# A change to a kernel

A Trainium2 kernel in Tile. Each change is traced through the code before it is run; then its result is given, and at the end why.

## The inputs

The reference program's inputs, by name, type and shape:

~~~text
x: float32 [2, 128, 64, 64]
L0_conv_gn_w: float32 [128]
L0_conv_gn_b: float32 [128]
L0_conv_w_qkv: float32 [384, 128]
L0_conv_b_qkv: float32 [384]
L0_conv_w_proj: float32 [128, 128]
L0_conv_b_proj: float32 [128]
L1_ffn_sigma: float32 [16]
L1_ffn_phi: float32 [4096, 16]
L1_ffn_M_u: float32 [4, 3, 128, 128]
L1_ffn_M_phi_plus: float32 [4, 16, 128, 128]
L1_ffn_M_phi_minus: float32 [4, 16, 128, 128]
L1_ffn_log_weights: float32 [4]
L1_ffn_gumbel: float32 [4]
~~~

## The kernel

This version passes the check below. Parts that the changes do not touch are left out, as marked.

~~~python
from contextlib import ExitStack
import numpy as np
import concourse.bacc as bacc
import concourse.bass as bass
import concourse.tile as tile
from concourse import mybir
from concourse._compat import with_exitstack
from concourse.bass_utils import run_bass_kernel_spmd
from concourse.masks import make_identity
F32 = mybir.dt.float32
F16 = mybir.dt.float16
BF16 = mybir.dt.bfloat16
AF = mybir.ActivationFunctionType
ALU = mybir.AluOpType
AX = mybir.AxisListType
P = 128
B, C, HH, WW = 2, 128, 64, 64
L = HH * WW
NH = 4
CH = C // NH
NT = L // P
NQ = L // 512
HALF = L // 2
GT = 3
BESIDE, DONE = (1, 5, 9), (2, 4, 6, 8)
NJ = HALF // P
NG = 32
NK = 16
NU = 3
NBR = 4
NI = 32
BP = NI // 2
NF = P
NW = NF // 4
NDI = 2 * BP - 1
TROW = NDI * NK
DROWS = 2 * BP + 1
WC = 4
NCH = NW // WC
QK_SCALE = 256.0
SCORE_SCALE = QK_SCALE**-2
MAX_SCORE = 9.5
NV = 3
SHIFT2 = 64.0
@with_exitstack
def conv_attn_hybrid(ctx: ExitStack, tc: tile.TileContext, io):
    nc = tc.nc
    const = ctx.enter_context(tc.tile_pool(name="const", bufs=1))
    dram = ctx.enter_context(tc.tile_pool(name="dram", bufs=1, space=bass.MemoryType.DRAM))
    ident = const.tile([P, P], F32, name="ident")
    make_identity(nc, ident)
    gmat = const.tile([P, P], F32, name="gmat")
    nc.sync.dma_start(gmat, io["gmat"])
    gnw = const.tile([P, 2], F32, name="gnw")
    nc.sync.dma_start(gnw, io["gn"])
    bp = const.tile([P, C], F32, name="bp")
    nc.gpsimd.dma_start(bp, io["bp"].partition_broadcast(P))
    neg_half = const.tile([P, NT], F32, name="neg_half")
    nc.gpsimd.memset(neg_half, -0.5)
    nshift = const.tile([P, 1], F32, name="nshift")
    nc.gpsimd.memset(nshift, -SHIFT2)
    bound = const.tile([1, B, NH], F32, name="bound")
    def rstd_of(out, var, scale, eps, n):
        nc.vector.tensor_scalar(out, var, scale, eps, ALU.mult, ALU.add)
        nc.gpsimd.tensor_tensor(out, out, neg_half[:, :n], ALU.pow)
    def pool(stack, name, bufs=1, **kw):
        return stack.enter_context(tc.tile_pool(name=name, bufs=bufs, reuse_waits="tile", **kw))
    def banks(stack):
        psum = pool(stack, "psum", 2, space=bass.MemoryType.PSUM)
        return psum, lambda name: psum.tile([P, 512], F32, tag="ms", name=name)
    def chain(*parts):
        for p in parts:
            yield from p
    def group_norm(b, bank, p1, px):
        xi = px.tile([P, L], F32, tag="a", name=f"xi{b}")
        xn = px.tile([P, L], F32, tag="b", name=f"xn{b}")
        st = p1.tile([P, NQ, 6], F32, tag="gst", name=f"gst{b}")
        yield xn
        for i in range(NQ):
            cols = bass.ts(i, 512)
            (nc.sync if i % 2 else nc.gpsimd).dma_start(xi[:, cols], io["x"][b][:, cols])
        for i in range(NQ):
            nc.vector.bn_stats(st[:, i, :], xi[:, bass.ts(i, 512)])
        mv = p1.tile([P, 2], F32, tag="gmv", name=f"gmv{b}")
        nc.vector.bn_aggr(mv, st)
        yield
        yield
        pm = bank(f"gn_mean{b}")
        nc.tensor.matmul(pm[:, 0:1], gmat, mv[:, 0:1], start=True, stop=True)
        g = p1.tile([P, 6], F32, tag="gg", name=f"gg{b}")
        mean, dev, var, rstd, sc, bi = (g[:, i : i + 1] for i in range(6))
        nc.vector.tensor_copy(mean, pm[:, 0:1])
        nc.vector.tensor_tensor(dev, mv[:, 0:1], mean, ALU.subtract)
        nc.vector.tensor_tensor(dev, dev, dev, ALU.mult)
        nc.vector.tensor_tensor(var, dev, mv[:, 1:2], ALU.add)
        yield
        pv = bank(f"gn_var{b}")
        nc.tensor.matmul(pv[:, 0:1], gmat, var, start=True, stop=True)
        n = float(NG * L)
        rstd_of(rstd, pv[:, 0:1], n / (n - 1.0), 1e-6, 1)
        nc.vector.tensor_tensor(sc, rstd, gnw[:, 0:1], ALU.mult)
        nc.vector.tensor_tensor(bi, mean, sc, ALU.mult)
        nc.vector.tensor_tensor(bi, gnw[:, 1:2], bi, ALU.subtract)
        xb = xi.rearrange("p (j i) -> p i j", i=NI)
        for i in range(NQ):
            nc.vector.tensor_scalar(
                xn[:, bass.ts(i, 512)].rearrange("p (i j) -> p i j", j=P),
                xb[:, 4 * i : 4 * i + 4, :],
                sc,
                bi,
                ALU.mult,
                ALU.add,
            )
        yield
    def to_tokens(b, tok, xn, bank):
        for i in range(NQ):
            pt = bank(f"xT{b}_{i}").rearrange("p (t c) -> p t c", c=C)
            for t in range(4):
                nc.tensor.transpose(pt[:, t, :], xn[:, bass.ts(4 * i + t, P)], ident)
            nc.vector.tensor_tensor(
                tok[b][:, 4 * i : 4 * i + 4, :],
                pt,
                bp.unsqueeze(1).to_broadcast([P, 4, C]),
                ALU.add,
            )
            yield
    def layer0(tok, px, beside_last):
        with ExitStack() as l0:
            p1 = pool(l0, "l0_1")
            p2 = pool(l0, "l0_2", 2)
            psum = pool(l0, "l0_psum", 2, space=bass.MemoryType.PSUM)
            def bank(name):
                return psum.tile([P, 512], F32, tag="ms", name=name, bufs=1)
            running = False
            def product(*args, **kw):
                i = nc.tensor.matmul(*args, **kw)
                if running:
                    tc.keep_in_program_order(i)
            wqk = p1.tile([P, 2, P], F32, name="wqk")
            nc.scalar.dma_start(wqk, io["wqk"])
            bqk = p1.tile([P, 2, 2], F32, name="bqk")
            nc.scalar.dma_start(bqk, io["bqk"])
            wv = p1.tile([P, C], F32, name="wv")
            nc.scalar.dma_start(wv, io["wv"])
            bv = p1.tile([P, C], F32, name="bv")
            nc.gpsimd.dma_start(bv, io["bv"].partition_broadcast(P))
            wp = p1.tile([P, C], F32, name="wp")
            nc.scalar.dma_start(wp, io["wpT"])
            heads = p1.tile([P, 2], F32, name="heads")
            nc.scalar.dma_start(heads, io["heads"])
            def prepare(b, pr, xn):
                u = f"{b}_{pr}"
                qs = p2.tile([P, 2, L], F16, tag="qs", name=f"qs{u}")
                ks = p2.tile([P, 2, L], F16, tag="ks", name=f"ks{u}")
                v = p2.tile([P, NT, 2, NV * CH + 1], BF16, tag="v", name=f"v{u}")
                size = p2.tile([P, NQ], F32, tag="size", name=f"size{u}")
                def rotate(i, hi, lo):
                    cols = bass.ts(i, 512)
                    tab = p2.tile([P, 2, 512], F32, tag="tab", name=f"tab{u}_{i}")
                    nc.gpsimd.dma_start(tab, io["rot"][pr][:, :, cols])
                    pa = bank(f"pa{u}_{i}")
                    product(pa, wqk[:, pr, :], xn[:, cols], start=True, stop=True)
                    t1 = p2.tile([P, 512], F32, tag="t1", name=f"t1{u}_{i}", bufs=1)
                    nc.vector.stream_shuffle(t1, pa, [c ^ 1 for c in range(32)])
                    t0 = p2.tile([P, 512], F32, tag="t0", name=f"t0{u}_{i}", bufs=1)
                    for part, t in enumerate((pa, t1)):
                        nc.vector.scalar_tensor_tensor(
                            (t0, t1)[part], t, bqk[:, pr, part : part + 1], tab[:, part, :], ALU.add, ALU.mult
                        )
                    nc.vector.tensor_tensor(t0, t0, t1, ALU.add)
                    nc.vector.tensor_reduce(
                        size[:, i : i + 1], t0, AX.X, ALU.max, apply_absolute_value=True
                    )
                    (nc.scalar.copy if (b, pr) == (0, 0) else nc.vector.tensor_copy)(hi, t0)
                    nc.vector.tensor_tensor(lo, t0, hi, ALU.subtract)
                    yield
                def values(i):
                    pv = bank(f"pv{u}_{i}")[:, : 2 * 2 * CH].rearrange("p (t g c) -> p t g c", g=2, c=CH)
                    for t in range(2):
                        product(
                            pv[:, t, :, :],
                            xn[:, bass.ts(2 * i + t, P)],
                            wv[:, 2 * CH * pr : 2 * CH * pr + 2 * CH],
                            start=True,
                            stop=True,
                        )
                    bvb = bv[:, 2 * CH * pr : 2 * CH * pr + 2 * CH].rearrange("p (g c) -> p g c", g=2)
                    left = p2.tile([P, 2, 2, CH], F32, tag="left", name=f"left{u}_{i}", bufs=1)
                    nc.vector.tensor_tensor(left, pv, bvb.unsqueeze(1).to_broadcast([P, 2, 2, CH]), ALU.add)
                    for n in range(NV):
                        dst = v[:, 2 * i : 2 * i + 2, :, CH * n : CH * n + CH]
                        nc.vector.tensor_copy(dst, left)
                        if n + 1 < NV:
                            nc.vector.tensor_tensor(left, left, dst, ALU.subtract)
                    yield
                def steps():
                    nc.gpsimd.memset(v[:, :, :, NV * CH :], 1.0)
                    for i2 in range(NQ // 2):
                        term = [
                            p2.tile([P, 1024], F16, tag=f"term{n}", name=f"term{n}{u}_{i2}") for n in range(2)
                        ]
                        for h in range(2):
                            yield from rotate(2 * i2 + h, *(x[:, bass.ts(h, 512)] for x in term))
                        for s, stack in enumerate((qs, ks)):
                            for g in range(2):
                                for r in range(4):
                                    src = term[r // 2 if s else r % 2]
                                    at = 64 * s + CH * g
                                    nc.sync.dma_start(
                                        stack[CH * r : CH * r + CH, g, bass.ts(i2, 1024)],
                                        src[at : at + CH, :],
                                    )
                        for h in range(4):
                            yield from values(4 * i2 + h)
                    top = p2.tile([P, 1], F32, tag="top", name=f"top{u}")
                    nc.vector.reduce_max(top, size, axis=AX.X)
                    keys = p2.tile([64, 1], F32, tag="keys", name=f"keys{u}")
                    nc.sync.dma_start(keys, top[64:, :])
                    yield
                    nc.vector.tensor_tensor(keys, keys, top[:64, :], ALU.mult)
                    yield
                    pk = bank(f"bound{u}")
                    nc.tensor.matmul(pk[0:1, 0:2], keys, heads[:64, :], start=True, stop=True)
                    nc.vector.tensor_copy(bound[:, b, 2 * pr : 2 * pr + 2], pk[0:1, 0:2])
                    yield
                return qs, ks, v, steps()
            ao = [None, None]
            def divide(b, h, c, accs):
                u = f"{b}_{h}_{c}"
                if h == 0 and c == 0:
                    ao[b] = p1.tile([P, L], F32, tag="ao", name=f"ao{b}")
                rows = slice(CH * h, CH * h + CH)
                own = ao[b][rows, bass.ts(c, 1024)]
                terms = [accs[CH * n : CH * n + CH, :] for n in range(NV)]
                rec = p2.tile([CH, 1024 // CH], F32, tag="rec", name=f"rec{u}")
                nc.sync.dma_start(rec, accs[NV * CH :, :].rearrange("o (r s) -> o r s", r=CH))
                nc.vector.tensor_tensor(own, terms[0], terms[1], ALU.add)
                yield
                nc.vector.tensor_tensor(own, own, terms[2], ALU.add)
                nc.vector.reciprocal(rec, rec)
                back = dram.tile([CH, 1024 // CH], F32, tag="rec", name=f"back{u}", bufs=4)
                nc.sync.dma_start(back, rec)
                yield
                times = accs[:CH, :]
                nc.sync.dma_start(times, back.rearrange("r s -> (r s)").partition_broadcast(CH))
                yield
                nc.vector.tensor_tensor(own, own, times, ALU.mult)
                yield
            def project(b, c):
                for i in range(4 * c, 4 * c + 4):
                    po = bank(f"po{b}_{i}")[:, : 2 * C].rearrange("p (t c) -> p t c", c=C)
                    for t in range(2):
                        product(po[:, t, :], ao[b][:, bass.ts(2 * i + t, P)], wp, start=True, stop=True)
                    dst = tok[b][:, 2 * i : 2 * i + 2, :]
                    nc.vector.tensor_tensor(dst, po, dst, ALU.add)
                    yield
            done = iter(())
            units = [(b, pr) for b in range(B) for pr in range(2)]
            norm = group_norm(0, bank, p1, px)
            xn = next(norm)
            for _ in norm:
                pass
            qs, ks, v, steps = prepare(0, 0, xn)
            for _ in steps:
                pass
            beside = to_tokens(0, tok, xn, bank)
            pending = []
            accs = None
            def weigh(acc, g, tiles, v, e):
                for n, t in enumerate(tiles):
                    product(
                        acc[: NV * CH + 1, :], v[:, t, g, :], e[:, n, :], start=(t == 0), stop=(t == NT - 1)
                    )
            def close(b, h, i, acc):
                nonlocal done, accs
                c, half = divmod(i, 2)
                if half == 0:
                    accs = p2.tile([NV * CH + 1, 1024], F32, tag="accs", name=f"accs{b}_{h}_{c}", bufs=1)
                nc.vector.tensor_copy(accs[:, bass.ts(half, 512)], acc[: NV * CH + 1, :])
                if half:
                    done = chain(done, divide(b, h, c, accs), project(b, c) if h == NH - 1 else ())
            def late():
                work, end = pending.pop(0)
                weigh(*work)
                if end is not None:
                    close(*end)
            running = True
            groups = [range(t, min(t + GT, NT)) for t in range(0, NT, GT)]
            for n, (b, pr) in enumerate(units):
                if n + 1 < len(units):
                    nxt = units[n + 1]
                    if nxt[1] == 0:
                        norm = group_norm(nxt[0], bank, p1, px)
                        xn = next(norm)
                        after = prepare(*nxt, xn)
                        beside = chain(beside, norm, after[3])
                    else:
                        after = prepare(*nxt, xn)
                        beside = chain(beside, after[3])
                else:
                    beside = beside_last(bank)
                for g in range(2):
                    for i in range(NQ):
                        acc = psum.tile([P, 512], F32, tag="acc", name=f"acc{b}_{pr}_{g}_{i}", bufs=1)
                        for m, tiles in enumerate(groups):
                            ps = psum.tile([P, GT, 512], F32, tag="st", name=f"s{b}_{pr}_{g}_{i}_{m}")
                            for k, t in enumerate(tiles):
                                product(
                                    ps[:, k, :],
                                    ks[:, g, bass.ts(t, P)],
                                    qs[:, g, bass.ts(i, 512)],
                                    start=True,
                                    stop=True,
                                )
                            e = p2.tile([P, GT, 512], F16, tag="e", name=f"e{b}_{pr}_{g}_{i}_{m}", bufs=3)
                            own = slice(0, len(tiles))
                            nc.scalar.activation(e[:, own, :], ps[:, own, :], AF.Exp, scale=SCORE_SCALE)
                            if len(pending) == 2:
                                late()
                            end = (b, 2 * pr + g, i, acc) if m + 1 == len(groups) else None
                            pending.append(((acc, g, tiles, v, e), end))
                            if m in BESIDE:
                                next(beside, None)
                            elif m in DONE:
                                next(done, None)
                if n + 1 < len(units):
                    for _ in beside:
                        pass
                    qs, ks, v, _ = after
                    beside = to_tokens(nxt[0], tok, xn, bank) if nxt[1] == 0 else iter(())
            while pending:
                late()
            for _ in chain(done, beside):
                pass
    def layer0_any(tok, px, beside_last):
        with ExitStack() as l0:
            psum, bank = banks(l0)
            p1 = pool(l0, "l0_1")
            p2 = pool(l0, "l0_2", 2)
            p3 = pool(l0, "l0_3", 3)
            def pair_bank(name):
                return psum.tile([P, 2, 512], F32, tag="st", name=name)
            def acc_bank(name):
                return psum.tile([P, 2, 512], F32, tag="acc", name=name, bufs=1)[:, 0, :]
            wqk = p1.tile([P, 2, 2, 2, P], F32, name="wqk")
            nc.scalar.dma_start(wqk, io["wqk_any"])
            bqk = p1.tile([P, 2, 2, 2], F32, name="bqk")
            nc.scalar.dma_start(bqk, io["bqk_any"])
            wv = p1.tile([P, C], F32, name="wv")
            nc.scalar.dma_start(wv, io["wv"])
            wp = p1.tile([2 * CH, 2, C], F32, name="wp")
            nc.scalar.dma_start(wp, io["wp"])
            bv = p1.tile([P, C], F32, name="bv")
            nc.gpsimd.dma_start(bv, io["bv"].partition_broadcast(P))
            ones = p1.tile([P, CH], F32, name="ones")
            nc.gpsimd.memset(ones, 1.0)
            def normed(b):
                steps = group_norm(b, bank, p1, px)
                xn = next(steps)
                for _ in steps:
                    pass
                for _ in to_tokens(b, tok, xn, bank):
                    pass
                return xn
            qz = [p1.tile([P, L], F32, name=f"qz{g}") for g in range(2)]
            for q in qz:
                nc.gpsimd.memset(q, 0.0)
            def keys_values(b, pr, xi):
                u = f"{b}_{pr}"
                k = p2.tile([P, L], F32, tag="k", name=f"k{u}")
                v = p2.tile([P, NT, 2, CH + 1], F32, tag="v", name=f"v{u}")
                def steps():
                    for i in range(NQ):
                        cols = bass.ts(i, 512)
                        t1, pa, tab = rotary_parts(b, pr, 1, i, xi)
                        nc.vector.scalar_tensor_tensor(
                            k[:, cols], pa, bqk[:, 1, pr, 0:1], tab[:, 0, :], ALU.add, ALU.mult
                        )
                        nc.gpsimd.tensor_tensor(k[:, cols], k[:, cols], t1, ALU.add)
                        yield
                    nc.gpsimd.memset(v[:, :, :, CH:], 1.0)
                    bvb = bv[:, 64 * pr : 64 * pr + 64].rearrange("p (g c) -> p g c", g=2)
                    for i in range(NT // 8):
                        pv = bank(f"pv{u}_{i}").rearrange("p (t g c) -> p t g c", g=2, c=CH)
                        for t in range(8):
                            nc.tensor.matmul(
                                pv[:, t, :, :],
                                xi[:, bass.ts(8 * i + t, P)],
                                wv[:, 64 * pr : 64 * pr + 64],
                                start=True,
                                stop=True,
                            )
                        nc.vector.tensor_tensor(
                            v[:, 8 * i : 8 * i + 8, :, 0:CH],
                            pv,
                            bvb.unsqueeze(1).to_broadcast([P, 8, 2, CH]),
                            ALU.add,
                        )
                        yield
                return k, v, steps()
            def rotary_parts(b, pr, s, i, xi):
                u = f"{b}_{pr}_{s}_{i}"
                cols = bass.ts(i, 512)
                tab = p2.tile([P, 2, 512], F32, tag="tab", name=f"tab{u}")
# ... lines 405 to 409 left out
                t1 = p2.tile([P, 512], F32, tag="t1", name=f"t1{u}")
# ... lines 411 to 413 left out
                return t1, pa, tab
            def queries(b, pr, i, xi):
                cols = bass.ts(i, 512)
                t1, pa, tab = rotary_parts(b, pr, 0, i, xi)
                for g in range(2):
                    rows = slice(64 * g, 64 * g + CH)
                    dst = qz[g][rows, cols]
                    nc.vector.scalar_tensor_tensor(
                        dst, pa[rows, :], bqk[rows, 0, pr, 0:1], tab[rows, 0, :], ALU.add, ALU.mult
                    )
                    nc.gpsimd.tensor_tensor(dst, dst, t1[rows, :], ALU.add)
                    nc.gpsimd.memset(qz[g][64 * g + CH : 64 * g + CH + 1, cols], 0.0)
            def row_maxima(b, pr, k):
                u = f"{b}_{pr}"
                part = p2.tile([P, 2, NT, NQ], F32, tag="part", name=f"part{u}")
# ... lines 429 to 436 left out
                neg = p2.tile([P, 2, NT], F32, tag="neg", name=f"neg{u}")
# ... lines 438 to 440 left out
                negT = p2.tile([2 * NT, P], F32, tag="negT", name=f"negT{u}")
# ... lines 442 to 448 left out
            def attend(b, pr, k, v, chunk_read, beside):
                u = f"{b}_{pr}"
                def finish(i, accs):
                    back = bank(f"rec{u}_{i}")
                    ao = p2.tile([2 * CH, 512], F32, tag="ao", name=f"ao{u}_{i}")
# ... lines 454 to 463 left out
                def weigh(acc, t, e):
                    for g in range(2):
                        nc.tensor.matmul(
                            acc[64 * g : 64 * g + CH + 1, :],
                            v[:, t, g, :],
                            e[:, g, :],
                            start=(t == 0),
                            stop=(t == NT - 1),
                        )
                done = None
                for i in range(NQ):
                    acc = acc_bank(f"acc{u}_{i}")
                    late = None
                    for t in range(NT):
# ... lines 478 to 482 left out
                        e = p3.tile([P, 2, 512], F32, tag="e", name=f"e{u}_{i}_{t}")
# ... lines 484 to 493 left out
                    accs = p2.tile([P, 512], F32, tag="accs", name=f"accs{u}_{i}")
# ... lines 495 to 521 left out
    tables = dram.tile([NF, 2, 2, 2 * TROW], F32, name="tables")
    rows = [dram.tile([2, DROWS, NF, C], F32, name=f"rows{b}") for b in range(B)]
    base = [dram.tile([C, NI, P], F32, name=f"base{b}") for b in range(B)]
    def layer_stats(p, src, u, eps=1e-5):
        mv = p.tile([P, NT, 2], F32, tag="lmv", name=f"lmv{u}", bufs=1)
        rs = p.tile([P, NT], F32, tag="lrs", name=f"lrs{u}", bufs=1)
        yield mv, rs
        for t in range(NT):
            st = p.tile([P, 6], F32, tag="lst", name=f"lst{u}_{t}", bufs=2)
            nc.vector.bn_stats(st, src[:, t, :])
            nc.vector.bn_aggr(mv[:, t, :], st)
            if t % 4 == 3:
                yield
        rstd_of(rs, mv[:, :, 1], 1.0, eps, NT)
        yield
    def normed(dst, src, stats, t):
        mv, rs = stats
        nc.vector.tensor_scalar(dst, src, mv[:, t, 0:1], rs[:, t : t + 1], ALU.subtract, ALU.mult)
    def weighted_sum(dst, src, w):
        nc.vector.tensor_scalar(dst, src[:, 0], w[:, 0:1], None, ALU.mult)
        for i in range(1, NBR):
            nc.vector.scalar_tensor_tensor(dst, src[:, i], w[:, i : i + 1], dst, ALU.mult, ALU.add)
    def network(layer0):
        with ExitStack() as st:
            layers(st, layer0)
    def layers(st, layer0):
        psum_a, right0, right1, right2 = (st.enter_context(ExitStack()) for _ in range(4))
        tok = [None, pool(right0, "tok1", side="right").tile([P, NI, C], F32, name="tok1")]
        tok[0] = pool(right1, "tok0", side="right").tile([P, NI, C], F32, name="tok0")
        px = pool(right2, "px", side="right")
        def normalise(b, p, ytag, yttag, bank):
            y = p.tile([P, NT, C], F32, tag=ytag, name=f"y{b}")
            yT = p.tile([P, L], F32, tag=yttag, name=f"yT{b}")
            def steps():
                stats = layer_stats(p, tok[b], f"a{b}")
                mv = next(stats)
                yield from stats
                for i in range(NQ):
                    for t in range(4 * i, 4 * i + 4):
                        normed(y[:, t, :], tok[b][:, t, :], mv, t)
                    yield
                    pt = bank(f"yT{b}_{i}")
                    for t in range(4):
                        nc.tensor.transpose(pt[:, bass.ts(t, P)], y[:, 4 * i + t, :], ident)
                    nc.vector.tensor_copy(yT[:, bass.ts(i, 512)], pt)
                    yield
            return y, yT, steps()
        ys = [None, None]
        def beside_last(bank):
            *ys[0], steps = normalise(0, px, "a", "b", bank)
            yield from steps
        layer0(tok, px, beside_last)
        psum, bank = banks(psum_a)
        ffw = pool(st, "ffw")
        mx = ffw.tile([P, NK, 2, C], F32, name="mx")
        gw = ffw.tile([P, 2, P], F32, name="gw")
        fw = ffw.tile([P, 4, NF], F32, name="fw")
        nc.sync.dma_start(fw, io["fw"])
        mu = ffw.tile([P, NU, C], F32, name="mu")
        mask = ffw.tile([P, P], F32, name="mask")
        pi = [pool(st, "ff_in0", 2), None]
        def filters(p):
            phi = p.tile([P, 2, TROW], F32, name="phi")
            nc.sync.dma_start(phi, io["phi"])
            yield
            for s in range(2):
                tb = p.tile([P, 2, 2 * TROW], F32, tag="tb", name=f"tb{s}")
# ... lines 589 to 600 left out
        def branch_weights(p):
            lg = p.tile([P, 2, NBR], F32, name="lg")
            nc.gpsimd.dma_start(lg[:, 0, :], io["log_weights"].partition_broadcast(P))
            nc.gpsimd.dma_start(lg[:, 1, :], io["gumbel"].partition_broadcast(P))
            z = p.tile([P, NBR], F32, name="z")
            nc.vector.tensor_tensor(z, lg[:, 0, :], lg[:, 1, :], ALU.add)
            zm = p.tile([P, 1], F32, name="zm")
            nc.vector.tensor_reduce(zm, z, AX.X, ALU.max, negate=True)
            zs = p.tile([P, 1], F32, name="zs")
            soft = p.tile([P, NBR], F32, name="soft")
# ... lines 611 to 613 left out
            sm = p.tile([P, 1], F32, name="sm")
            nc.vector.reduce_max(sm, soft, axis=AX.X)
            top = p.tile([P, NBR], F32, name="top")
            nc.vector.tensor_scalar(top, soft, sm, None, ALU.is_equal)
            free = p.tile([P, NBR], F32, name="free")
# ... lines 619 to 624 left out
            wbr = p.tile([P, NBR], F32, name="wbr")
            nc.vector.tensor_tensor(wbr, top, soft, ALU.subtract)
            nc.vector.tensor_tensor(wbr, wbr, soft, ALU.add)
            ends = p.tile([P, NBR, P], F32, name="ends")
# ... lines 629 to 631 left out
        def matrices(p):
            wbr = branch_weights(p)
            mu_raw = p.tile([P, NBR, NU, C], F32, tag="raw", name="mu_raw")
# ... lines 635 to 638 left out
            sig = p.tile([P, NK], F32, name="sig")
            nc.gpsimd.dma_start(sig, io["sigma"].partition_broadcast(P))
            quarter = p.tile([P, NK], F32, name="quarter")
            nc.gpsimd.memset(quarter, 0.25)
            nc.gpsimd.tensor_tensor(sig, sig, quarter, ALU.pow)
            coef = p.tile([P, NK, NBR], F32, name="coef")
# ... lines 645 to 647 left out
            for k in range(NK):
                raw = p.tile([P, NBR, 2, C], F32, tag="raw", name=f"raw{k}")
# ... lines 650 to 652 left out
                pm = p.tile([P, 2, C], F32, tag="pm", name=f"pm{k}")
# ... lines 654 to 657 left out
        def attend(b, p, y, yT, beside):
            den = p.tile([P, NT, NQ], F32, tag="den", name=f"den{b}")
            oT = p.tile([P, NQ, 512], F32, tag="oT", name=f"oT{b}")
            def scores(j, i, e, h):
                ps = psum.tile([P, 2, 512], F32, tag="st", name=f"y{b}_{j}_{i}_{h}")
                for q in range(2):
                    t = 4 * j + 2 * h + q
                    nc.tensor.matmul(
                        ps[:, q, :], yT[:, bass.ts(t, P)], yT[:, bass.ts(i, 512)], start=True, stop=True
                    )
                for q in range(2):
                    t = 4 * j + 2 * h + q
                    nc.scalar.activation(
                        e[:, 2 * h + q, :], ps[:, q, :], AF.Exp, bias=nshift, accum_out=den[:, t, i : i + 1]
                    )
            def turn(j, i, e, u):
                pt = bank(f"eT{b}_{j}_{i}_{u}")
                for t in range(4):
                    nc.tensor.transpose(pt[:, bass.ts(t, P)], e[:, t, bass.ts(u, P)], ident)
                eT = p.tile([P, 512], F32, tag="eT", name=f"eT{b}_{j}_{i}_{u}", bufs=5)
                nc.scalar.activation(eT, pt, AF.Copy, accum_out=den[:, 4 * i + u, j : j + 1])
                return eT
            def weigh(acc, first, es, start, stop):
                for t, e in enumerate(es):
                    nc.tensor.matmul(
                        acc, y[:, first + t, :], e, start=(start and t == 0), stop=(stop and t == len(es) - 1)
                    )
            def close(j, acc):
                fin = p.tile([P, 512], F32, tag="fin", name=f"fin{b}_{j}")
                if j:
                    nc.vector.tensor_tensor(fin, acc[:, 0, :], oT[:, j, :], ALU.add)
                else:
                    nc.vector.tensor_copy(fin, acc[:, 0, :])
                rden = p.tile([P, 4], F32, tag="rden", name=f"rden{b}_{j}")
                nc.vector.reduce_sum(rden, den[:, 4 * j : 4 * j + 4, :], axis=AX.X)
                nc.vector.reciprocal(rden, rden)
                pt = bank(f"o{b}_{j}")
                for t in range(4):
                    nc.tensor.transpose(pt[:, bass.ts(t, P)], fin[:, bass.ts(t, P)], ident)
                for t in range(4):
                    dst = tok[b][:, 4 * j + t, :]
                    nc.vector.scalar_tensor_tensor(
                        dst, pt[:, bass.ts(t, P)], rden[:, t : t + 1], dst, ALU.mult, ALU.add
                    )
# ... lines 702 to 717 left out
            for j in range(NQ):
                acc = psum.tile([P, 2, 512], F32, tag="acc", name=f"oacc{b}_{j}", bufs=1)
                for i in range(j, NQ):
                    e = p.tile([P, 4, 512], F32, tag="e", name=f"ey{b}_{j}_{i}", bufs=2)
# ... lines 722 to 736 left out
        def feed(b, p, bank):
# ... lines 738 to 741 left out
            def taps(i, uT):
                oc = p.tile([P, 4, P], F32, tag="oc", name=f"oc{b}_{i}", bufs=1)
# ... lines 744 to 757 left out
            for i in range(NQ):
                un = p.tile([P, 4, C], F32, tag="un", name=f"un{b}_{i}")
# ... lines 760 to 762 left out
                for c in range(2):
                    uh = p.tile([P, 4, C], F32, tag="uh", name=f"uh{b}_{i}_{c}")
# ... lines 765 to 772 left out
                uT = p.tile([P, 6, P], F32, tag="uT0" if i == 0 else "uT", name=f"uT{b}_{i}", bufs=1 if i == 0 else 2)
# ... lines 774 to 785 left out
            ul = p.tile([P, 2, C], F32, tag="ul", name=f"ul{b}", bufs=1)
# ... lines 787 to 818 left out
        def ordered(instruction):
            return tc.keep_in_program_order(instruction)
        def one_bank(name):
            return pc.tile([P, 512], F32, tag="bk", name=name)
        STREAM = {(0, 0): 0, (0, 1): 2, (1, 0): 1, (1, 1): 0}
        FIRST = (0, BP + 1, BP)
        def chunk(b, ro, ch, s):
            u = f"{b}_{ro}_{ch}_{s}"
            tt = pi[s].tile([P, WC, 2 * BP * NK], F32, tag="tt", name=f"tt{u}")
            ut = pi[s].tile([P, WC, C], F32, tag="ut", name=f"ut{u}")
# ... lines 829 to 843 left out
        def convolve(u, tt, ut, x):
            for w in range(WC):
                for g2 in range(2):
                    pu = pc.tile([P, 2, 512], F32, tag="cv", name=f"cv{u}_{w}_{g2}", bufs=3)
# ... lines 848 to 856 left out
        def mix(ch, s, x, acc, oh):
            for k in range(NK):
                ordered(
                    nc.tensor.matmul(
                        acc, mx[:, k, s, :], x[:, k, :], start=(s == 0 and k == 0), stop=(s == 1 and k == NK - 1)
                    )
                )
                if (k + 1) % (NK // WC) == 0 and k + 1 < NK:
                    yield
            if s == 1:
                (nc.scalar.copy if ch % 2 else nc.vector.tensor_copy)(oh[:, bass.ts(ch, 512)], acc)
            yield
        def back(b, ro, oh, outs, p):
# ... lines 870 to 873 left out
            if ro == 0:
                outs[b] = p.tile([P, L], F32, tag="out", name=f"out{b}", bufs=1)
            outr = outs[b].rearrange("p (j q r) -> p r q j", q=BP, r=2)
            for p4 in range(BP // 4):
                u = f"{b}_{ro}_{p4}"
                had = p.tile([P, 4, P], F32, tag="had", name=f"had{u}")
                nc.sync.dma_start(had, baser[:, ro, 4 * p4 : 4 * p4 + 4, :])
                v = p.tile([P, 2, 4, C], F32, tag="v", name=f"v{u}")
# ... lines 882 to 899 left out
        beside = feed(1, late_pool, one_bank)
        for b in range(B):
            for ro in range(2):
                oh = po.tile([P, L], F32, tag="oh", name=f"oh{b}_{ro}")
                for ch in range(NCH):
                    acc = pc.tile([P, 512], F32, tag="acc", name=f"m{b}_{ro}_{ch}")
                    for s in range(2):
                        u = f"{b}_{ro}_{ch}_{s}"
                        tt, ut = chunk(b, ro, ch, s)
                        x = px.tile([P, NK, WC * 4 * 2 * BP], F32, tag="x", name=f"x{u}")
# ... lines 910 to 920 left out
        for _ in chain(late, beside):
            pass
    network(layer0)
    most = const.tile([1, 1], F32, name="most")
    nc.vector.tensor_reduce(most, bound.rearrange("o b h -> o (b h)"), AX.X, ALU.max)
    bad = const.tile([1, 1], F32, name="bad")
    nc.vector.tensor_scalar(bad, most, MAX_SCORE / SCORE_SCALE, None, ALU.is_le)
    nc.vector.tensor_scalar(bad, bad, -1.0, 1.0, ALU.mult, ALU.add)
    flag = const.tile([1, 1], mybir.dt.int32, name="flag")
# ... lines 930 to 933 left out
def _rotary():
# ... lines 935 to 942 left out
    cos = np.repeat(np.cos(freqs), 2, axis=1).T
    scale = 1.0 / np.sqrt(np.sqrt(CH))
    sign = np.where(np.arange(C) % 2 == 0, -1.0, 1.0)[:, None]
    tab = np.zeros((2, P, 2, L), np.float32)
    for h in range(NH):
        pr, g = divmod(h, 2)
        own = slice(CH * h, CH * h + CH)
        tab[pr, 64 * g : 64 * g + CH, 0] = cos[own] * scale
        tab[pr, 64 * g : 64 * g + CH, 1] = (sin * sign)[own] * scale
        tab[pr, 64 * g + CH, 0] = 1.0
    both = np.stack([cos * scale, sin * sign * scale], axis=1) * QK_SCALE
    both = both.reshape(2, 1, 2 * CH, 2, L).repeat(2, axis=1).reshape(2, P, 2, L)
    order = (NI * np.arange(P) + np.arange(NI)[:, None]).ravel()
    return both.astype(np.float32)[..., order], tab[..., order]
def _filters(phi):
    lag = BP * np.arange(P)[:, None] + BP - 1 - np.arange(NDI)
    rows = np.zeros((BP + HALF, 2, NK), np.float32)
    rows[BP:] = phi.reshape(HALF, 2, NK)
    return rows[BP + lag].transpose(0, 2, 1, 3).reshape(P, 2, TROW)
def _transforms():
    w, j = np.arange(NF), np.arange(P)
    def turn(n):
        theta = np.pi * ((2 * w + 1) * n % (4 * NF)) / (2 * NF)
        return [np.cos(theta), -np.sin(theta)]
    fw = np.stack(turn(j[:, None]) + turn(j[:, None] + 1), axis=1)
    gw = np.stack(turn(j[:, None]), axis=1).transpose(2, 1, 0) / NF
    gw = gw.reshape(4, NW, 2, P).swapaxes(0, 1).reshape(NF, 2, P)
    return {"fw": fw.astype(np.float32), "gw": gw.astype(np.float32)}
def _layouts(a):
    w, bias = a["L0_conv_w_qkv"], a["L0_conv_b_qkv"]
    wqk = np.zeros((P, 2, 2, 2, P), np.float32)
    bqk = np.zeros((P, 2, 2, 2), np.float32)
    for s in range(2):
        for h in range(NH):
            pr, g = divmod(h, 2)
            rows = slice(64 * g, 64 * g + CH)
            for sw in range(2):
                ch = C * s + (CH * h + np.arange(CH) ^ sw)
                wqk[:, s, pr, sw, rows] = w[ch].T
                bqk[rows, s, pr, sw] = bias[ch]
            if s == 1:
                bqk[64 * g + CH, s, pr, 0] = 1.0
    pairs = np.arange(C).reshape(2, 1, 2 * CH) + C * np.arange(2)[:, None]
    pairs = pairs.reshape(2, P)
    both = np.stack([pairs, pairs ^ 1], axis=1)
    heads = np.kron(np.eye(2), np.ones((CH, 1)))
    rot, rot_any = _rotary()
    wp = a["L0_conv_w_proj"].T.reshape(2, 2 * CH, C).transpose(1, 0, 2)
    out = {
        "x": a["x"].reshape(B, C, L),
        "gmat": np.kron(np.full((NG, NG), 1.0 / NG), np.eye(C // NG)).astype(np.float32),
        "gn": np.stack([a["L0_conv_gn_w"], a["L0_conv_gn_b"]], axis=1),
        "wqk": w[pairs].transpose(2, 0, 1),
        "bqk": bias[both].transpose(2, 0, 1),
        "wqk_any": wqk,
        "bqk_any": bqk,
        "wv": w[2 * C :].T,
        "bv": bias[2 * C :],
        "wp": wp,
        "wpT": a["L0_conv_w_proj"].T,
        "heads": np.tile(heads, (2, 1)).astype(np.float32),
        "bp": a["L0_conv_b_proj"],
        "rot": rot,
        "rot_any": rot_any,
        "sigma": a["L1_ffn_sigma"],
# ... lines 1008 to 1015 left out
    }
    return {n: np.ascontiguousarray(v) for n, v in out.items()}
def kernel(**inputs):
    arrays = _layouts({n: np.asarray(v) for n, v in inputs.items()})
    nc = bacc.Bacc("TRN2", target_bir_lowering=False, num_devices=1)
    io = {
        n: nc.dram_tensor(f"in_{n}", v.shape, mybir.dt.from_np(v.dtype), kind="ExternalInput").ap()
        for n, v in arrays.items()
    }
    io["out"] = nc.dram_tensor("out", (B, C, L), F32, kind="ExternalOutput").ap()
    with tile.TileContext(nc) as tc:
        conv_attn_hybrid(tc, io)
    r = run_bass_kernel_spmd(nc, [{f"in_{n}": v for n, v in arrays.items()}], core_ids=[0])
    return r.results[0]["out"].reshape(B, C, HH, WW)
~~~

## The check

Each version is built for the chip and then run in the instruction-level simulator with its race detector on. The run must end, and the outputs must be finite and agree with the reference within bounds. A version can fail by a data race, a semaphore race, a deadlock, NaN or inf, wrong values, a read of memory that it has not written, or a refusal by the build. The simulator fills memory that was never written with NaN and refuses most reads of bytes that still belong to an earlier tile. Tile gives a tile its slot at its first write; tiles of one tag take their slots in the order in which the code first writes them, while other ready work may be reordered; a deadlock over slots is found when the kernel is built.

## Change 1, to the kernel above

~~~diff
--- before.py
+++ after.py
@@ -78,9 +78,13 @@
         yield xn
         for i in range(NQ):
             cols = bass.ts(i, 512)
-            (nc.sync if i % 2 else nc.gpsimd).dma_start(xi[:, cols], io["x"][b][:, cols])
+            load = (nc.sync if i % 2 else nc.gpsimd).dma_start(xi[:, cols], io["x"][b][:, cols])
+            if b:
+                tc.keep_in_program_order(load)
         for i in range(NQ):
-            nc.vector.bn_stats(st[:, i, :], xi[:, bass.ts(i, 512)])
+            stats = nc.vector.bn_stats(st[:, i, :], xi[:, bass.ts(i, 512)])
+            if b:
+                tc.keep_in_program_order(stats)
         mv = p1.tile([P, 2], F32, tag="gmv", name=f"gmv{b}")
         nc.vector.bn_aggr(mv, st)
         yield
@@ -103,14 +107,12 @@
         nc.vector.tensor_tensor(bi, gnw[:, 1:2], bi, ALU.subtract)
         xb = xi.rearrange("p (j i) -> p i j", i=NI)
         for i in range(NQ):
-            nc.vector.tensor_scalar(
-                xn[:, bass.ts(i, 512)].rearrange("p (i j) -> p i j", j=P),
-                xb[:, 4 * i : 4 * i + 4, :],
-                sc,
-                bi,
-                ALU.mult,
-                ALU.add,
-            )
+            dst = xn[:, bass.ts(i, 512)].rearrange("p (i j) -> p i j", j=P)
+            src = xb[:, 4 * i : 4 * i + 4, :]
+            if b == 0 and i >= NQ // 2:
+                nc.scalar.activation(dst, src, AF.Identity, bias=bi, scale=sc)
+            else:
+                nc.vector.tensor_scalar(dst, src, sc, bi, ALU.mult, ALU.add)
         yield
     def to_tokens(b, tok, xn, bank):
         for i in range(NQ):
@@ -131,13 +133,12 @@
             psum = pool(l0, "l0_psum", 2, space=bass.MemoryType.PSUM)
             def bank(name):
                 return psum.tile([P, 512], F32, tag="ms", name=name, bufs=1)
-            running = False
             def product(*args, **kw):
-                i = nc.tensor.matmul(*args, **kw)
-                if running:
-                    tc.keep_in_program_order(i)
+                tc.keep_in_program_order(nc.tensor.matmul(*args, **kw))
             wqk = p1.tile([P, 2, P], F32, name="wqk")
-            nc.scalar.dma_start(wqk, io["wqk"])
+            nc.scalar.dma_start(wqk, io["wqk"][:, :2])
+            partner = p2.tile([P, P], F32, tag="accs", name="partner", bufs=1)
+            nc.scalar.dma_start(partner, io["wqk"][:, 2])
             bqk = p1.tile([P, 2, 2], F32, name="bqk")
             nc.scalar.dma_start(bqk, io["bqk"])
             wv = p1.tile([P, C], F32, name="wv")
@@ -154,64 +155,81 @@
                 ks = p2.tile([P, 2, L], F16, tag="ks", name=f"ks{u}")
                 v = p2.tile([P, NT, 2, NV * CH + 1], BF16, tag="v", name=f"v{u}")
                 size = p2.tile([P, NQ], F32, tag="size", name=f"size{u}")
-                def rotate(i, hi, lo):
+                first = (b, pr) == (0, 0)
+                def rotate(i, hi, lo, bank):
                     cols = bass.ts(i, 512)
                     tab = p2.tile([P, 2, 512], F32, tag="tab", name=f"tab{u}_{i}")
-                    nc.gpsimd.dma_start(tab, io["rot"][pr][:, :, cols])
+                    (nc.sync if first else nc.gpsimd).dma_start(tab, io["rot"][pr][:, :, cols])
+                    t = [p2.tile([P, 512], F32, tag=f"t{n}", name=f"t{n}{u}_{i}", bufs=1) for n in range(2)]
                     pa = bank(f"pa{u}_{i}")
                     product(pa, wqk[:, pr, :], xn[:, cols], start=True, stop=True)
-                    t1 = p2.tile([P, 512], F32, tag="t1", name=f"t1{u}_{i}", bufs=1)
-                    nc.vector.stream_shuffle(t1, pa, [c ^ 1 for c in range(32)])
-                    t0 = p2.tile([P, 512], F32, tag="t0", name=f"t0{u}_{i}", bufs=1)
-                    for part, t in enumerate((pa, t1)):
+                    if first:
+                        other = bank(f"pb{u}_{i}")
+                        product(other, partner, xn[:, cols], start=True, stop=True)
+                    else:
+                        other = t[1]
+                        nc.vector.stream_shuffle(other, pa, [c ^ 1 for c in range(32)])
+                    for n, src in enumerate((pa, other)):
                         nc.vector.scalar_tensor_tensor(
-                            (t0, t1)[part], t, bqk[:, pr, part : part + 1], tab[:, part, :], ALU.add, ALU.mult
+                            t[n], src, bqk[:, pr, n : n + 1], tab[:, n, :], ALU.add, ALU.mult
                         )
-                    nc.vector.tensor_tensor(t0, t0, t1, ALU.add)
+                    nc.vector.tensor_tensor(t[0], t[0], t[1], ALU.add)
+                    (nc.scalar.copy if first else nc.vector.tensor_copy)(hi, t[0])
+                    nc.vector.tensor_tensor(lo, t[0], hi, ALU.subtract)
                     nc.vector.tensor_reduce(
-                        size[:, i : i + 1], t0, AX.X, ALU.max, apply_absolute_value=True
+                        size[:, i : i + 1], t[0], AX.X, ALU.max, apply_absolute_value=True
                     )
-                    (nc.scalar.copy if (b, pr) == (0, 0) else nc.vector.tensor_copy)(hi, t0)
-                    nc.vector.tensor_tensor(lo, t0, hi, ALU.subtract)
-                    yield
-                def values(i):
-                    pv = bank(f"pv{u}_{i}")[:, : 2 * 2 * CH].rearrange("p (t g c) -> p t g c", g=2, c=CH)
-                    for t in range(2):
+                    yield
+                def values(at, n, bank):
+                    pv = bank(f"pv{u}_{at}")[:, : 2 * CH * n].rearrange("p (t g c) -> p t g c", g=2, c=CH)
+                    for t in range(n):
                         product(
                             pv[:, t, :, :],
-                            xn[:, bass.ts(2 * i + t, P)],
+                            xn[:, bass.ts(at + t, P)],
                             wv[:, 2 * CH * pr : 2 * CH * pr + 2 * CH],
                             start=True,
                             stop=True,
                         )
                     bvb = bv[:, 2 * CH * pr : 2 * CH * pr + 2 * CH].rearrange("p (g c) -> p g c", g=2)
-                    left = p2.tile([P, 2, 2, CH], F32, tag="left", name=f"left{u}_{i}", bufs=1)
-                    nc.vector.tensor_tensor(left, pv, bvb.unsqueeze(1).to_broadcast([P, 2, 2, CH]), ALU.add)
-                    for n in range(NV):
-                        dst = v[:, 2 * i : 2 * i + 2, :, CH * n : CH * n + CH]
-                        nc.vector.tensor_copy(dst, left)
-                        if n + 1 < NV:
-                            nc.vector.tensor_tensor(left, left, dst, ALU.subtract)
-                    yield
+                    left = p2.tile([P, n, 2, CH], F32, tag="left", name=f"left{u}_{at}", bufs=1)
+                    nc.vector.tensor_tensor(left, pv, bvb.unsqueeze(1).to_broadcast([P, n, 2, CH]), ALU.add)
+                    for k in range(NV):
+                        dst = v[:, at : at + n, :, CH * k : CH * k + CH]
+                        (nc.scalar.copy if first else nc.vector.tensor_copy)(dst, left)
+                        if k + 1 < NV:
+                            (nc.gpsimd if first else nc.vector).tensor_tensor(left, left, dst, ALU.subtract)
+                    yield
+                def stacks(i2, term):
+                    for s, stack in enumerate((qs, ks)):
+                        for g in range(2):
+                            for r in range(4):
+                                src = term[r // 2 if s else r % 2]
+                                at = 64 * s + CH * g
+                                (nc.gpsimd if first and s == 0 else nc.sync).dma_start(
+                                    stack[CH * r : CH * r + CH, g, bass.ts(i2, 1024)],
+                                    src[at : at + CH, :],
+                                )
+                def terms(i2):
+                    return [p2.tile([P, 1024], F16, tag=f"term{n}", name=f"term{n}{u}_{i2}") for n in range(2)]
                 def steps():
                     nc.gpsimd.memset(v[:, :, :, NV * CH :], 1.0)
                     for i2 in range(NQ // 2):
-                        term = [
-                            p2.tile([P, 1024], F16, tag=f"term{n}", name=f"term{n}{u}_{i2}") for n in range(2)
-                        ]
+                        term = terms(i2)
                         for h in range(2):
-                            yield from rotate(2 * i2 + h, *(x[:, bass.ts(h, 512)] for x in term))
-                        for s, stack in enumerate((qs, ks)):
-                            for g in range(2):
-                                for r in range(4):
-                                    src = term[r // 2 if s else r % 2]
-                                    at = 64 * s + CH * g
-                                    nc.sync.dma_start(
-                                        stack[CH * r : CH * r + CH, g, bass.ts(i2, 1024)],
-                                        src[at : at + CH, :],
-                                    )
-                        for h in range(4):
-                            yield from values(4 * i2 + h)
+                            halves = [x[:, bass.ts(h, 512)] for x in term]
+                            if first:
+                                ps = psum.tile([P, GT, 512], F32, tag="st", name=f"first{i2}_{h}")
+                                parts = iter(range(GT))
+                                yield from rotate(2 * i2 + h, *halves, lambda name: ps[:, next(parts), :])
+                                if h:
+                                    stacks(i2, term)
+                                yield from values(8 * i2 + 4 * h, 4, lambda name: ps[:, next(parts), :])
+                            else:
+                                yield from rotate(2 * i2 + h, *halves, bank)
+                        if not first:
+                            stacks(i2, term)
+                            for t in range(0, 8, 2):
+                                yield from values(8 * i2 + t, 2, bank)
                     top = p2.tile([P, 1], F32, tag="top", name=f"top{u}")
                     nc.vector.reduce_max(top, size, axis=AX.X)
                     keys = p2.tile([64, 1], F32, tag="keys", name=f"keys{u}")
@@ -261,11 +279,10 @@
             for _ in norm:
                 pass
             qs, ks, v, steps = prepare(0, 0, xn)
-            for _ in steps:
-                pass
-            beside = to_tokens(0, tok, xn, bank)
+            beside = chain(steps, to_tokens(0, tok, xn, bank))
             pending = []
             accs = None
+            started = 0
             def weigh(acc, g, tiles, v, e):
                 for n, t in enumerate(tiles):
                     product(
@@ -284,7 +301,6 @@
                 weigh(*work)
                 if end is not None:
                     close(*end)
-            running = True
             groups = [range(t, min(t + GT, NT)) for t in range(0, NT, GT)]
             for n, (b, pr) in enumerate(units):
                 if n + 1 < len(units):
@@ -303,6 +319,9 @@
                     for i in range(NQ):
                         acc = psum.tile([P, 512], F32, tag="acc", name=f"acc{b}_{pr}_{g}_{i}", bufs=1)
                         for m, tiles in enumerate(groups):
+                            while started < min(4 * (tiles[-1] // 8) + 8, 16):
+                                next(beside)
+                                started += 1
                             ps = psum.tile([P, GT, 512], F32, tag="st", name=f"s{b}_{pr}_{g}_{i}_{m}")
                             for k, t in enumerate(tiles):
                                 product(
@@ -319,7 +338,7 @@
                                 late()
                             end = (b, 2 * pr + g, i, acc) if m + 1 == len(groups) else None
                             pending.append(((acc, g, tiles, v, e), end))
-                            if m in BESIDE:
+                            if m in BESIDE and (n, g, i) != (0, 0, 0):
                                 next(beside, None)
                             elif m in DONE:
                                 next(done, None)
@@ -992,7 +1011,7 @@
         "x": a["x"].reshape(B, C, L),
         "gmat": np.kron(np.full((NG, NG), 1.0 / NG), np.eye(C // NG)).astype(np.float32),
         "gn": np.stack([a["L0_conv_gn_w"], a["L0_conv_gn_b"]], axis=1),
-        "wqk": w[pairs].transpose(2, 0, 1),
+        "wqk": w[np.concatenate([pairs, pairs[:1] ^ 1])].transpose(2, 0, 1),
         "bqk": bias[both].transpose(2, 0, 1),
         "wqk_any": wqk,
         "bqk_any": bqk,
~~~

### Trace

1. The hunks in order.
 - `group_norm`: for `b` = 1 the x loads and `bn_stats` are marked with `keep_in_program_order`. For `b` = 0, `i` 4..7, ScalarE Identity writes `xn` in place of VectorE.
 - `layer0`: every `product` is now marked. `wqk` loads `[:, :2]`, and the new `partner` [128,128] F32 takes tag "accs" (bufs=1).
 - `prepare`: `rotate` takes `bank`. For the first unit a second product with `partner` replaces the shuffle, and the size reduction moves. `values(at, n, bank)` grows `left` to [P,4,2,32]. `stacks` and `terms` are split out. The first unit uses an "st" tile of three banks.
 - Driver: the first `steps` joins `beside`, and a `while started` loop pulls it. BESIDE is skipped for (0,0,0).
 - Host: `wqk` has a third slab.

2. Host slab. `pairs` is (2,128). `np.concatenate([pairs, pairs[:1] ^ 1])` is (3,128), so `w[...]` is (3,128,128) and transposes to (C,3,128). `io["wqk"][:, :2]` is [128,2,128] and `[:, 2]` is [128,128], which match both tiles. Is slab 2 the swapped pair of unit `pr` = 0? Row c of `other` is channel `pairs[0][c] ^ 1`, the value that the shuffle `c ^ 1` took from `pa`. The bias `bqk[:, 0, 1]` comes from `pairs ^ 1`. The values agree.

3. Who writes the keys before they are read? For the first unit each `i2` yields four times: rotate h0, values h0, rotate h1, then (after `stacks`) values h1.
 - m=0: `tiles[-1]`=2, limit 4*0+8 = 8, so blocks 0 and 1 are complete, stacks included (the 8th `next` emits `stacks(1)` and its values). Key tiles 0..15 and v tiles 0..15 exist.
 - m=2: tiles 6,7,8, limit 12. Block 2 is emitted and block 1 was already there.
 - m=5: tiles 15,16,17, `17//8`=2, limit min(16,16)=16. Tile 16 needs block 2, present.
 - m=10: tiles 30,31, limit min(20,16)=16, no trip.
 Queries: `i`=0 needs columns 0..511, in block 0. `i`=1 and later come after all 16. The `v` ones memset is in the first `next`. `weigh` runs two groups later still. Every read has its writer earlier in the trace, so Tile orders it.

4. Could the loop raise StopIteration or pull the wrong generator? At n=0 `beside = chain(beside, after[3])` and its head is `steps`, with 16 yields before `top`. `started` stops at 16. In later units the limit never exceeds 16, so there are no trips. The tail (`top`, `keys`, bound, then the eight `to_tokens` steps) comes on BESIDE turns or in the flush before `qs, ks, v, _ = after`. `bound[:, 0, 0:2]` is therefore written before the final reduction.

5. PSUM. "st" is 3 banks × 2 bufs = 6, "ms" 1, "acc" 1: 8 banks. The new tiles `first{i2}_{h}` share "st". `parts` gives 0 to `pa`, 1 to `other`, 2 to `values`: exactly three draws. Part k is 512 F32 = one whole bank. `values` takes 2*32*4 = 256 columns and splits them as 4×2×32. Each of its four products has start=True over its own columns, and nothing accumulates across them, so the cleared bits do no harm. VectorE reads one PSUM operand per `scalar_tensor_tensor`; the other tensor is `tab` in SBUF. GPSIMD's new subtract takes `left` and `dst`, both SBUF.

6. Can a half-used "st" tile block the slots? Each tile is used over two yields, and the limits 8, 12, 16 are even, so the loop never leaves one open when `s..._m` is made. Sequence before the first score: first0_0, first0_1, first1_0, first1_1, then s0_0_0_0_0, each taking a slot after the tile two back. The marked products follow the same code order. What first1_0 waits on (first0_0's vector reads) comes earlier in code. No wait points forward.

7. `partner` in "accs" with bufs=1. Its last reader is the rotate of `i`=7, emitted by m=5 of the first `i`. The first `accs` write is in `close` for (0,0,0), reached two groups into `i`=1. That vector copy waits for the release of `partner`, whose readers are all earlier marked products; these do not depend on `accs`. No cycle. The max size is 4096 bytes, unchanged.

8. Other single-buffer tags. `t0`/`t1` are first written by the vector op or the shuffle in code order. The moved `tensor_reduce` still reads `t[0]` after the add and before the next unit step overwrites it. `left` is written by VectorE, read by ScalarE copy, updated by GPSIMD from `dst`, then copied again: a three-engine chain on tracked tiles. `term` has 2 bufs; `terms(2)` waits for the DMAs of `stacks(0)`, earlier in code. Is a GPSIMD to GPSIMD dependency across Q7 cores present in `left`? Both subtracts use the same partitions, so the same core, and a ScalarE copy lies between.

9. SBUF total in layer 0, since `left` grows from 512 to 1024 bytes. Per partition with 32-byte padding:
 - const, final scalars included: 1856.
 - tok 32768. px "a"+"b" 32768, plus lmv 256, lrs 128, lst 64 from `beside_last`: 33216.
 - l0_1: gst 192, gmv 32, gg 32, wqk 1024, bqk 32, wv/bv/wp 1536, heads 32, ao 16384: 19264.
 - l0_2: qs 32768, ks 32768, v 24832, size 64, tab 8192, t0+t1 4096, left 1024, term 8192, top+keys 128, e 9216, accs 4096, rec 256: 125632.
 Sum 212736. The Trainium skill's SBUF page gives about 208 KiB usable, 212992. It fits, but only narrowly. A separate 512-byte `partner` would not fit, which the "accs" tag avoids. Anything that `make_identity` allocates in a pool of its own is not printed, so this is narrow.

10. ScalarE Identity. `bias=bi, scale=sc` are [P,1] slices of `gg`, and the skill's ScalarE page describes one fused scale-and-bias with per-partition pointer operands. `dst` and `src` are both [128,4,128]. Only one rounding differs from the two-step form, negligible. ScalarE copies to BF16 in `values` leave a residue that the next term picks up, so the three-term split holds whichever way the copy rounds.

11. Marked loads and `bn_stats` for `b` = 1. They are on sync, gpsimd and vector. Could the order meet the "a" slot in a cycle? The load waits for xi0's readers (`bn_stats` and the normalising ops of `b`=0), all earlier. Later marked products of the score loop come after them in code, so if the order spans engines it still runs forward. The data waits remain. For `xn`, xn1's first write waits for the readers of xn0 in units (0,0) and (0,1) and `to_tokens`; those in (0,1) were flushed at the end of n=0.

12. Stack DMAs are split over gpsimd and sync. They write disjoint row blocks `CH*r` and columns, and Tile orders them against the products through the tiles. Queue order is not relied on.

13. Weighing. No forward wait, no unwritten read and no illegal operand was found. The riskiest new access is the score product's read of `ks`/`qs` while the first unit is still being prepared, closed by `while started < min(4 * (tiles[-1] // 8) + 8, 16)`. The remaining doubts are the narrow SBUF margin and the marking of DMAs, whose handling is not visible. The forecast is a pass.

Verdict before the run: it passes the check (chance of passing: 86 in 100).

### Result

The version passed the check. It also gave the right result on a Trainium2 chip.

## Why change 1 passed

A near version read memory that it had not written, or went out of bounds:

~~~text
RuntimeError: Attempt to read data for sbuf tensor ks0_0_159 (id: 28) accessed memory that's uninitialized
~~~

From that version to this one:

~~~diff
--- before.py
+++ after.py
@@ -222,9 +222,11 @@
                                 parts = iter(range(GT))
                                 yield from rotate(2 * i2 + h, *halves, lambda name: ps[:, next(parts), :])
+                                if h:
+                                    stacks(i2, term)
                                 yield from values(8 * i2 + 4 * h, 4, lambda name: ps[:, next(parts), :])
                             else:
                                 yield from rotate(2 * i2 + h, *halves, bank)
-                        stacks(i2, term)
                         if not first:
+                            stacks(i2, term)
                             for t in range(0, 8, 2):
                                 yield from values(8 * i2 + t, 2, bank)
~~~

The easiest place to break is the first use of the last key block. Score group m=8 of `(n, g, i) == (0, 0, 0)` takes tiles 24, 25 and 26, so it reads `ks` from column 3072, which only `stacks(3, term)` fills. By then the loop has made all 16 pulls that `min(4 * (tiles[-1] // 8) + 8, 16)` allows, and `(n, g, i) != (0, 0, 0)` blocks further ones.

A generator runs only up to its next `yield`. In this version pull 15 ends in the rotate of h=1; pull 16 passes `if h:`, emits `stacks(i2, term)`, and ends in `values`. The copies into `ks` therefore precede the score product in the code, and Tile tracks that dependency.

In the near version `stacks(i2, term)` stood after the h loop. Pull 16 stopped inside the last `values`, leaving `stacks(3, term)` for a 17th pull, first made at i=1, m=1. Earlier blocks were safe because each next block's first pull released them. The message names `ks0_0_159` as uninitialized; the likely reader is the product on tile 24. The rule comes from Python generator behaviour in the code, and the message confirms the unwritten read.

The trace in hindsight. Step 3 decided it: "the 8th `next` emits `stacks(1)` and its values" is the ordering that the near version lacked. Step 13 credits only the `while` line; that line also stands in the near version, so it needs `stacks` before the last `values` yield. The trace skipped m=8, the first group that needs block 3.

Step 9 recounts to 212736 bytes, narrowly under the page's about 208 KiB. The pass settles that the kernel fits and that the marked DMAs build without deadlock; the separate `partner` buffer was not run. Step 9's unprinted `make_identity` storage and step 11's marking rule rested on unseen code. The chip result came from its own run.

To carry over. When straight-line preparation becomes a generator pulled a fixed number of times, check that every write needed by the consumer is emitted before the last counted `yield`, and test the last block as well as the first.
